# A change to a kernel

A Trainium2 kernel in raw Bass. Each change is traced through the code before it is run; then its result is given, and at the end why.

## The inputs

The reference program's inputs, by name, type and shape:

~~~text
L0_attn_x: float32 [16, 256, 128]
L0_attn_in_proj_w: float32 [772, 128]
L0_attn_conv_w: float32 [512, 4]
L0_attn_conv_b: float32 [512]
L0_attn_dt_bias: float32 [4]
L0_attn_A_log: float32 [4]
L0_attn_D: float32 [4]
L0_attn_norm_w: float32 [256]
L0_attn_out_proj_w: float32 [128, 256]
L0_attn_ln_w: float32 [128]
L0_attn_ln_b: float32 [128]
L0_ffn_w_q: float32 [128, 512]
L0_ffn_w_k: float32 [128, 512]
L0_ffn_w_gate: float32 [128, 64]
L0_ffn_value_experts: float32 [8, 8, 128, 64]
L0_ffn_output_experts: float32 [8, 8, 64, 128]
L1_attn_Wq: float32 [128, 128]
L1_attn_bq: float32 [128]
L1_attn_Wk: float32 [128, 128]
L1_attn_bk: float32 [128]
L1_attn_Wv: float32 [128, 128]
L1_attn_bv: float32 [128]
L1_attn_gamma: float32 [128]
L1_attn_beta: float32 [128]
L1_ffn_phi: float32 [128, 64, 32]
L1_ffn_W: float32 [64, 128, 128]
L1_ffn_b: float32 [64, 128]
~~~

## The kernel

This version passes the check below. Parts that the changes do not touch are left out, as marked.

~~~python
# ... lines 1 to 5 stand in the diff
F32R = mybir.dt.float32r
BF16 = mybir.dt.bfloat16
I32 = mybir.dt.int32
ALU = mybir.AluOpType
ACT = mybir.ActivationFunctionType
AX = mybir.AxisListType
NB, L, D = 16, 256, 128
P = 128
C = L // P
NH, HD = 4, 64
DI = NH * HD
NCH = (DI + 2 * D) // P
TAPS = 4
EPS = 1e-5
# ... lines 20 to 27 left out
NX, NS = 64, 32
S = NX * NS
SB = S // P
# ... lines 31 to 37 left out
def wait(eng, sem, value):
    if not isinstance(value, int) or value > 0:
        eng.wait_ge(sem, value)
# ... lines 41 to 56 left out
def build(nc, x, xT, in_wT, conv_w, conv_b, dt_bias, A_log, Dh, norm_w, out_wT, ln_w, ln_b,
# ... lines 58 to 61 left out
    x3T_dram = nc.dram_tensor("x3_T", (D, NB * L), F32, kind="Internal").ap()
    ctx = ExitStack()
    with ctx:
        x3_stored = ctx.enter_context(nc.semaphore("x3_stored"))
        token_blocks(nc, ctx, x, xT, in_wT, conv_w, conv_b, dt_bias, A_log, Dh, norm_w, out_wT, ln_w, ln_b,
                     w_q, w_k, w_gate, v_exp, o_exp, WqkvT, bq, bk, bv, gamma, beta,
                     ident, causal, neg_blocks, strict_low, upper, head_of, rot, cosT, sinT, w8,
                     x3_dram, x3T_dram, x3_stored)
        soft_experts(nc, ctx, x3_dram, x3T_dram, x3_stored, phi, W, b_exp, ident, out)
def row(ap, n):
    return ap.rearrange("(a n) -> a n", a=1).to_broadcast([P, n])
def token_blocks(nc, kept, x, xT, in_wT, conv_w, conv_b, dt_bias, A_log, Dh, norm_w, out_wT, ln_w, ln_b,
                 w_q, w_k, w_gate, v_exp, o_exp, WqkvT, bq, bk, bv, gamma, beta,
                 ident, causal, neg_blocks, strict_low, upper, head_of, rot, cosT, sinT, w8,
                 x3_dram, x3T_dram, x3_stored):
    with ExitStack() as ctx:
        def sb(name, shape, dt=F32):
            return ctx.enter_context(nc.sbuf_tensor(name, [P] + shape, dt))
        def sem(name):
            return kept.enter_context(nc.semaphore(name))
        id_f = sb("id_f", [P])
# ... lines 83 to 95 left out
        in_w = sb("in_w", [2 * DI + 2 * D + NH])
# ... lines 97 to 135 left out
        sp = sb("sp", [TT, NH])
# ... lines 137 to 139 left out
        xt_in = sb("xt_in", [2, L])
# ... lines 141 to 155 left out
        st = sb("st", [DI])
        inter = sb("inter", [NH, HD])
        tz = sb("tz", [C, DI])
        sz = sb("sz", [C, DI])
        ya = sb("ya", [C, DI])
        yg = sb("yg", [C, DI])
        sq = sb("sq", [DI])
# ... lines 163 to 168 left out
        x1H = sb("x1H", [2, L], F32R)
# ... lines 170 to 212 left out
        bank = [ctx.enter_context(nc.psum_tensor(f"bk{i}", [P, C, 512], F32)) for i in (0, 2)]
        ps_v = bank
        ps_s = [bank[k // 2][:, k % 2, :] for k in range(SCB)]
        ps_o = ctx.enter_context(nc.psum_tensor("ps_o", [P, C, 512], F32))
        ps_a = ctx.enter_context(nc.psum_tensor("ps_a", [P, 512], F32))
        ps_c = ctx.enter_context(nc.psum_tensor("ps_c", [P, 512], F32))
# ... lines 219 to 227 left out
        names = """a_step a_xbc_ps a_cin a_conv a_th a_xbc a_z_ps a_tz a_sz a_am a_seg_ps a_lx a_mx a_xt_ps a_xd
            a_bg_ps a_btok a_ep a_gm a_xst a_st_ps a_st a_int_ps a_int a_y_ps a_y a_yg a_sq a_yt_ps a_yt
            a_op_ps a_r a_xb a_n a_x1t_ps a_x1h a_x1l a_x1
            b_g_ps b_eg b_gate b_oht_ps b_oht b_qk_ps b_qk b_v_ps b_v0 b_v b_vg b_s_ps b_max b_p b_pt_ps b_pt
            b_pv b_rg b_on b_ot_ps b_ot b_m_ps b_mo b_oe b_oa b_oat_ps b_r b_x2t_ps b_x2t
# ... lines 233 to 235 left out
        norms = {n: {k: sem(f"{n}_{k}") for k in ("moments", "rstd", "rows")}
                 for n in ("rms", "ln1", "ln2", "lnB", "lnC", "lnD")}
        nbuf = {n: (sb(f"{n}_st", [C, 6]), sb(f"{n}_mv", [C, 2]), sb(f"{n}_v", [C]), sb(f"{n}_h", [C]),
                    sb(f"{n}_y", [C]), sb(f"{n}_t", [C])) for n in norms}
        CONSTS = [(id_f, ident), (causal_s, causal), (negb_f, neg_blocks), (low_s, strict_low), (upp_s, upper),
# ... lines 241 to 255 left out
        def var_of(n):
            return nbuf[n][1][:, :, 1] if n != "rms" else ssq[:]
# ... lines 258 to 266 left out
        def rsqrt(pool, n, b, scale, eps, source, per):
            _, _, v, h, y, t = nbuf[n]
            newton(pool, wait_apart, norms[n]["rstd"], RSQRT_OPS * b, (source, per * b + per), var_of(n), scale, eps,
                   v, h, y, t)
        def scale_rows(dve, n, src, dst, b):
            wait(dve, norms[n]["rstd"], RSQRT_OPS * (b + 1))
            for c in range(C):
                dve.tensor_scalar(dst[:, c, :], src[:, c, :], nbuf[n][1][:, c, 0:1], rstd_of(n)[:, c:c + 1],
                                  ALU.subtract, ALU.mult).then_inc(norms[n]["rows"], 1)
        block = ctx.enter_context(nc.Block())
        @block.sync
        def _(sp):
# ... lines 279 to 287 left out
            def load(b, u):
# ... lines 289 to 294 left out
                sp.dma_start(xt_in[:, u, :], xT[:, bass.ds(b * L, L)]).then_inc(x_in_sem[u], 16)
                sp.dma_start(x_in[:, u, :, :], x[bass.ds(b * L, L), :].rearrange("(c p) d -> p c d", p=P)
                             ).then_inc(x_in_sem[u], 16)
            def store(b):
# ... lines 299 to 306 left out
                sp.dma_start(x3T_dram[:, bass.ds(b * L, L)], x3T[:]).then_inc(x3_stored, 16)
# ... lines 308 to 319 left out
        def _(pe):
# ... lines 321 to 324 left out
            def a_xbc(b, u, r, half):
                if half == 0:
                    wait(pe, x_in_sem[u], 32 * (r + 1))
                    wait(pe, q["a_y"], b)
                else:
                    wait(pe, q["a_cin"], 2 * b + 1)
                for j in range(2):
                    ch = DI + (2 * half + j) * P
                    last = pe.matmul(ps_a[:, j * L:(j + 1) * L], in_w[:, ch:ch + P], xt_in[:, u, :],
                                     start=True, stop=True, skip_group_check=True)
                last.then_inc(q["a_xbc_ps"], 1)
            def a_z(b, u):
                wait(pe, q["a_cin"], 2 * b + 2)
                wait(pe, q["a_x1h"], b)
                wait(pe, q["a_x1l"], b)
                for c in range(C):
                    last = pe.matmul(ps_a[:, c * DI:(c + 1) * DI], xt_in[:, u, c * P:(c + 1) * P], in_w[:, 0:DI],
# ... lines 342 to 351 left out
            def a_xt(b):
                wait(pe, q["a_xbc"], b + 1)
                wait(pe, q["a_lx"], C * b + 2)
                for c in range(C):
                    for j in range(2):
                        last = pe.transpose(ps_a[:, c * DI + j * P:c * DI + (j + 1) * P],
                                            xbc[:, j, c * P:(c + 1) * P], id_f[:])
                last.then_inc(q["a_xt_ps"], 1)
            def a_bg(b):
                wait(pe, q["a_xd"], 2 * b + 2)
                pe.transpose(ps_a[:, 0:P], xbc[:, 2, 0:P], id_f[:])
# ... lines 363 to 367 left out
            def a_state(b):
# ... lines 369 to 372 left out
                pe.matmul(ps_a[:, 0:DI], btok[:], xst[:].rearrange("p h d -> p (h d)"),
                          start=True, stop=True, skip_group_check=True).then_inc(q["a_st_ps"], 1)
            def a_inter(b):
                wait(pe, q["a_st"], b + 1)
                pe.matmul(ps_a[:, DI:2 * DI], xbc[:, 3, P:2 * P], st[:],
                          start=True, stop=True, skip_group_check=True).then_inc(q["a_int_ps"], 1)
            def a_y(b):
                wait(pe, q["a_mx"], C * b + C)
                wait(pe, q["a_int"], 2 * b + 1)
                for c in range(C):
                    for h in range(NH):
                        last = pe.matmul(ps_a[:, c * DI + h * HD:c * DI + (h + 1) * HD], mx[:, c, h, :],
                                         xd[:, c, h, :], start=True, stop=True, skip_group_check=True)
                last.then_inc(q["a_y_ps"], 1)
            def a_yt(b, more):
                wait(pe, q["a_yg"], b + 1)
                if more:
                    wait(pe, q["a_cin"], 2 * b + 4)
                for j in range(2):
                    for c in range(C):
                        last = pe.transpose(ps_a[:, j * L + c * P:j * L + (c + 1) * P],
                                            yg[:, c, j * P:(j + 1) * P], id_f[:])
                last.then_inc(q["a_yt_ps"], 1)
            def a_op(b):
                wait(pe, q["a_yt"], b + 1)
                for c in range(C):
                    for j in range(2):
                        last = pe.matmul(ps_a[:, c * D:(c + 1) * D], yT[:, j, c * P:(c + 1) * P], out_w[:, j, :],
                                         start=(j == 0), stop=(j == 1), skip_group_check=True)
                last.then_inc(q["a_op_ps"], 1)
            def a_x1t(b, u):
                wait(pe, q["a_x1"], b + 1)
                for c in range(C):
                    last = pe.transpose(ps_a[:, c * P:(c + 1) * P], x1[:, u, c, :], id_f[:])
                last.then_inc(q["a_x1t_ps"], 1)
            def b_gates(b, u):
                wait(pe, q["a_x1h"], b + 1)
                wait(pe, q["a_x1l"], b + 1)
                wait(pe, q["b_r"], b)
                for c in range(C):
                    cols = slice(c * P, (c + 1) * P)
                    last = mm3(ps_o[:, 1, c * 64:c * 64 + 64], x1H[:, u, cols], x1L[:, u, cols], wgH[:], wgL[:])
                last.then_inc(q["b_g_ps"], 1)
            def b_qk(b, u, hp):
                wait(pe, q["b_mo"], NE * b)
                bankq = ps_v[hp // 2][:, hp % 2, :]
                pe_cols = slice(hp * P, (hp + 1) * P)
                mm3(bankq[:, 0:L], wqH[:, pe_cols], wqL[:, pe_cols], x1H[:, u, :], x1L[:, u, :])
                mm3(bankq[:, L:2 * L], wkH[:, pe_cols], wkL[:, pe_cols], x1H[:, u, :], x1L[:, u, :]
                    ).then_inc(q["b_qk_ps"], 1)
            def b_values(b, u, e):
                if e < 2:
                    wait(pe, q["b_qk"], HP * b + 2 * e + 2)
                elif e == 2:
                    wait(pe, q["b_v0"], b + 1)
                else:
                    wait(pe, q["b_v"], (NE - 1) * b + e - 2)
                for c in range(C):
                    cols = slice(c * P, (c + 1) * P)
                    last = mm3(ps_v[e % 2][:, c, :], x1H[:, u, cols], x1L[:, u, cols], veH[:, e, :], veL[:, e, :])
                last.then_inc(q["b_v_ps"], 1)
            def b_oht(b):
                wait(pe, q["b_gate"], 7 * b + 7)
                wait(pe, q["b_x2t"], b)
                pe.transpose(ps_o[:, 1, P:2 * P], oh[:].rearrange("p c h e -> p (c h e)"), id_f[:]
# ... lines 438 to 451 left out
            def b_turn(b, h):
# ... lines 453 to 455 left out
                for k in range(3):
                    last = pe.transpose(ps_v[1][:, 1, k * P:(k + 1) * P], pr[:, h % 2, k, :], id_f[:])
# ... lines 458 to 470 left out
            def b_ot(b):
                for c in range(C):
                    wait(pe, q["b_on"], C * b + c + 1)
                    for hp in range(HP):
                        last = pe.transpose(ps_v[0][:, hp // 2, (hp % 2) * L + c * P:(hp % 2) * L + (c + 1) * P],
                                            on[:, c, hp * P:(hp + 1) * P], id_f[:])
                last.then_inc(q["b_ot_ps"], 1)
            def b_mask(b, e):
# ... lines 479 to 481 left out
                elif e == 1:
                    wait(pe, q["b_ot"], b + 1)
                else:
                    wait(pe, q["b_mo"], NE * b + e - 1)
                for hp in range(HP):
                    for c in range(C):
                        rows = slice(64 * c, 64 * c + 64)
                        last = pe.matmul(ps_v[k][:, c, hp * P:(hp + 1) * P],
                                         pick[rows, hp, e, :, :].rearrange("p a k -> p (a k)"), ohT[rows, :],
                                         start=True, stop=True, skip_group_check=True)
                last.then_inc(q["b_m_ps"], 1)
            def b_out(b, e):
                wait(pe, q["b_mo"], NE * b + e + 1)
                for hp in range(HP):
                    last = pe.matmul(ps_o[:, 0, 0:L], oe[:, hp, e, :], mo[:, e % 2, hp, :],
                                     start=(e == 0 and hp == 0), stop=(e == NE - 1 and hp == HP - 1),
                                     skip_group_check=True)
                last.then_inc(q["b_oe"], 1)
            def b_oat(b):
                wait(pe, q["b_oa"], b + 1)
                for c in range(C):
                    last = pe.transpose(ps_o[:, 1, c * P:(c + 1) * P], oa[:, c * P:(c + 1) * P], id_f[:])
                last.then_inc(q["b_oat_ps"], 1)
            def b_x2t(b, u, more):
                wait(pe, norms["lnB"]["rows"], C * (b + 1))
                if more:
                    wait(pe, q["b_eg"], b + 2)
                for c in range(C):
                    last = pe.transpose(ps_o[:, 1, L + c * P:L + (c + 1) * P], x2[:, u, c, :], id_f[:])
# ... lines 511 to 529 left out
            def c_krt(b):
                wait(pe, q["c_qr"], 3 * b + 3)
                for c in range(C):
                    last = pe.transpose(ps_c[:, c * P:(c + 1) * P], qr[:, 1, c * P:(c + 1) * P], id_f[:])
# ... lines 534 to 549 left out
            def c_x3t(b):
                wait(pe, q["c_x3"], b + 1)
                for c in range(C):
                    last = pe.transpose(ps_c[:, c * P:(c + 1) * P], x3[:, c, :], id_f[:])
                last.then_inc(q["c_x3t_ps"], 1)
            pe.wait_ge(x_all_in, 16)
            pe.wait_ge(ready, READY)
            for n in range(TT):
                last = pe.matmul(ps_a[:, n * NH:(n + 1) * NH], x_all[:, n * P:(n + 1) * P],
                                 in_w[:, 2 * DI + 2 * D:2 * DI + 2 * D + NH], start=True, stop=True,
                                 skip_group_check=True)
            last.then_inc(dt_ps, 1)
            pe.wait_ge(prep, PREP)
            pe.wait_ge(prep_act, PREP_ACT)
            pe.wait_ge(oe_in, 16)
            pe.wait_ge(soft, 1)
# ... lines 566 to 578 stand in the diff
                    if b:
                        b_values(t - 1, 1 - u, e)
                    if c and e == 0:
                        b_x2t(t - 2, u, b)
                    if c and e == 1:
                        c_qk(t - 2, u)
                    if a and e in (0, 1):
                        a_seg(t, e)
                    if a and e == 3:
                        a_xt(t)
                    if a and e == 5:
                        a_bg(t)
                    if a and e == 7:
                        a_state(t)
                    if c and e == 2:
# ... lines 594 to 600 stand in the diff
                    b_scores(t - 1, 0)
                    b_scores(t - 1, 1)
                for h in range(HB):
                    if b and h < HB - 2:
                        b_scores(t - 1, h + 2)
                    if c and h == 0:
                        c_kv(t - 2)
                    if a and h == 1:
# ... lines 609 to 615 stand in the diff
                    if b:
                        b_turn(t - 1, h)
                        if h >= 1:
                            b_pv(t - 1, h - 1)
                if b:
                    b_pv(t - 1, HB - 1)
                if more:
                    a_xbc(t + 1, 1 - u, r1, 1)
                if a:
# ... lines 625 to 633 stand in the diff
                    if b:
                        b_out(t - 1, e)
                    if c and e == 2:
                        c_x3t(t - 2)
                    if a and e == 6:
                        a_x1t(t, u)
            for half in range(2):
                a_xbc(0, 0, 0, half)
            slot(0, 0, True, False, False, True)
            slot(0, 1, True, True, False, True)
            with pe.Fori(1, NB // 2 - 1) as pair:
                for u in range(2):
                    slot(pair, u, True, True, True, True)
            slot(NB // 2 - 1, 0, True, True, True, True)
# ... lines 648 to 651 left out
        def _(act):
            def copy(dst, src):
                return nc.scalar.activation(dst, src, ACT.Copy)
            def a_cin(b, half):
                wait(act, q["a_xbc_ps"], 2 * b + half + 1)
                wait(act, q["a_conv"], NCH * TAPS * b)
# ... lines 658 to 664 left out
            def a_th(b):
                wait(act, q["a_conv"], NCH * TAPS * (b + 1))
# ... lines 667 to 680 left out
            def a_st(b):
                wait(act, q["a_st_ps"], b + 1)
                wait(act, q["a_int_ps"], b)
                copy(st[:], ps_a[:, 0:DI]).then_inc(q["a_st"], 1)
            def a_sq(b):
                wait(act, q["a_yg"], b + 1)
                for c in range(C):
                    if c == 1:
                        wait(act, q["a_sq"], C * b + 1)
                    nc.scalar.activation(sq[:], yg[:, c, :], ACT.Square, scale=0.5, accum_out=ssq[:, c:c + 1]
                                         ).then_inc(q["a_sq"], 1)
# ... lines 692 to 695 left out
            def a_x1h(b, u):
                wait(act, q["a_x1t_ps"], b + 1)
                wait(act, q["b_v_ps"], NE * (b - 1))
                copy(x1H[:, u, :], ps_a[:, 0:L]).then_inc(q["a_x1h"], 1)
            def b_eg(b):
                wait(act, q["b_g_ps"], b + 1)
                wait(act, q["b_gate"], 7 * b)
                nc.scalar.activation(eg[:].rearrange("p c h e -> p (c h e)"), ps_o[:, 1, 0:P], ACT.Exp, scale=-1.0
                                     ).then_inc(q["b_eg"], 1)
            def b_qk(b, hp):
                wait(act, q["b_qk_ps"], HP * b + hp + 1)
                wait(act, q["b_s_ps"], HB * b)
                copy(qk[:, hp, :, :].rearrange("p a n -> p (a n)"), ps_v[hp // 2][:, hp % 2, :]
# ... lines 709 to 717 left out
            def b_probs(b, h):
                wait(act, q["b_max"], 3 * HB * b + 3 * h + 3)
# ... lines 720 to 735 left out
            def b_ot(b):
                wait(act, q["b_ot_ps"], b + 1)
                wait(act, q["b_mo"], NE * b)
                copy(oT[:].rearrange("p (a b) n -> p a (b n)", a=2), ps_v[0][:]).then_inc(q["b_ot"], 1)
# ... lines 740 to 754 left out
                copy(kr[:].rearrange("p c d -> p (c d)"), ps_c[:, 0:L]).then_inc(q["c_kr"], 1)
            def c_x3t(b):
                wait(act, q["c_x3t_ps"], b + 1)
                wait(act, x3_stored, 32 * b)
                copy(x3T[:], ps_c[:, 0:L]).then_inc(q["c_x3t"], 1)
            act.wait_ge(ready, READY)
            copy(wqH[:], wq_f[:]).then_inc(prep_act, 1)
            copy(wkH[:], wk_f[:]).then_inc(prep_act, 1)
            copy(wgH[:], wg_f[:]).then_inc(prep_act, 1)
            copy(veH[:].rearrange("p e n -> p (e n)"), ve_f[:]).then_inc(prep_act, 1)
            nc.scalar.activation(ea[:], alog[:], ACT.Exp).then_inc(prep_act, 1)
            act.wait_ge(soft, 2)
            nc.scalar.activation(su[:], sa[:], ACT.Exp, scale=-1.0).then_inc(soft_act, 1)
            def slot(r, u, a, b, c, more):
# ... lines 769 to 779 stand in the diff
                    b_x2t(t - 2, u)
                for e in range(NE):
                    if b and e == 0:
                        b_v0(t - 1)
                    if a and e == 0:
                        a_lx(t, 0)
                    if c and e == 0:
                        c_gelu(t - 2)
                    if a and e == 1:
                        a_lx(t, 1)
                    if a and e == 5:
                        a_btok(t)
                    if c and e == 6:
                        c_kr(t - 2)
                if b:
                    b_oht(t - 1)
                if b:
                    b_probs(t - 1, 0)
                for h in range(HB):
                    if b and h < HB - 1:
                        b_probs(t - 1, h + 1)
                    if b:
# ... lines 802 to 810 stand in the diff
                if a:
                    a_yt(t)
                if b:
                    b_ot(t - 1)
                if c:
                    c_x3t(t - 2)
                if more:
                    a_th(t + 1)
                if a:
                    a_x1h(t, u)
            for half in range(2):
                a_cin(0, half)
            a_th(0)
            slot(0, 0, True, False, False, True)
# ... lines 825 to 833 left out
        def _(dve):
# ... lines 835 to 839 left out
            def a_conv(b, half, taps=range(TAPS)):
                if half == 0:
                    wait(dve, q["a_th"], b)
                    wait(dve, q["a_xbc"], b)
                wait(dve, q["a_cin"], 2 * b + half + 1)
                n0 = NCH * TAPS * b + 2 * TAPS * half
                for k in taps:
                    for j in range(2):
                        ch = 2 * half + j
                        tap = TAPS - 1 - k
                        if k == 0:
                            ins = V.tensor_scalar(cacc[:, ch, :], cin[:, ch, tap:tap + L], cw[:, ch, tap:tap + 1],
                                                  cb[:, ch:ch + 1], ALU.mult, ALU.add)
                        else:
                            wait(dve, q["a_conv"], n0 + 2 * (k - 1) + j + 1)
                            ins = V.scalar_tensor_tensor(cacc[:, ch, :], cin[:, ch, tap:tap + L],
                                                         cw[:, ch, tap:tap + 1], cacc[:, ch, :], ALU.mult, ALU.add)
                        ins.then_inc(q["a_conv"], 1)
# ... lines 858 to 891 left out
            def a_int(b):
                wait(dve, q["a_int_ps"], b + 1)
                wait(dve, q["a_ep"], b + 1)
                V.tensor_tensor(inter[:], ps_a[:, DI:2 * DI].rearrange("p (h d) -> p h d", h=NH),
# ... lines 896 to 898 left out
            def a_y(b):
                wait(dve, q["a_y_ps"], b + 1)
                wait(dve, q["a_int"], 2 * b + 2)
                V.tensor_tensor(ya[:].rearrange("p c n -> p (c n)"), ps_a[:], xD[:].rearrange("p c h d -> p (c h d)"),
                                ALU.add).then_inc(q["a_y"], 1)
                wait(dve, q["a_y"], b + 1)
                wait(dve, q["a_sq"], C * b)
                wait(dve, q["a_yt_ps"], b)
                V.tensor_tensor(yg[:], ya[:], sz[:], ALU.mult).then_inc(q["a_yg"], 1)
            def a_res(b, u):
                V_r = rstd_of("rms")
                wait(dve, norms["rms"]["rstd"], RSQRT_OPS * (b + 1))
                wait(dve, q["a_op_ps"], b + 1)
                V.tensor_scalar(V_r[:], V_r[:], 0.5, None, ALU.mult).then_inc(norms["rms"]["rows"], 1)
                wait(dve, norms["rms"]["rows"], b + 1)
# ... lines 914 to 930 left out
            def a_ln2(b, u):
                wait(dve, norms["lnB"]["rows"], C * (b - 1))
                wait(dve, norms["ln2"]["rstd"], RSQRT_OPS * (b + 1))
                for c in range(C):
                    ins = V.tensor_scalar(x1[:, u, c, :], na[:, c, :], nbuf["ln2"][1][:, c, 0:1],
                                          rstd_of("ln2")[:, c:c + 1], ALU.subtract, ALU.mult)
                ins.then_inc(q["a_x1"], 1)
            def a_x1l(b, u):
                wait(dve, q["a_x1h"], b + 1)
                V.tensor_tensor(x1L[:, u, :], ps_a[:, 0:L], x1H[:, u, :].bitcast(F32), ALU.subtract
                                ).then_inc(q["a_x1l"], 1)
            def b_gate(b):
                k = 7 * b
                n = q["b_gate"]
                wait(dve, q["b_eg"], b + 1)
# ... lines 946 to 977 left out
            def b_max(b, h):
                n, k = q["b_max"], 3 * HB * b + 3 * h
                wait(dve, q["b_s_ps"], HB * b + h + 1)
                if h >= SCB:
                    wait(dve, q["b_p"], 2 * HB * b + 2 * (h - SCB + 1))
                V.tensor_reduce(r3[:, h % SCB, :], ps_s[h % SCB][:, 0:3 * P].rearrange("p (a b) -> p a b", a=3),
                                AX.X, ALU.max).then_inc(n, 1)
                wait(dve, n, k + 1)
                V.tensor_scalar(n3[:, h % SCB, :], r3[:, h % SCB, :], -SCALE, None, ALU.mult).then_inc(n, 1)
                wait(dve, n, k + 2)
                V.tensor_tensor(n3[:, h % SCB, 1:2], n3[:, h % SCB, 1:2], n3[:, h % SCB, 2:3], ALU.min).then_inc(n, 1)
# ... lines 989 to 1000 left out
            def b_mo(b, e):
                wait(dve, q["b_m_ps"], NE * b + e + 1)
                if e == 0:
                    wait(dve, q["b_ot"], b + 1)
# ... lines 1005 to 1067 left out
            def c_x3(b):
                wait(dve, norms["lnD"]["rstd"], RSQRT_OPS * (b + 1))
                wait(dve, x3_stored, 32 * b)
                for c in range(C):
                    ins = V.tensor_scalar(x3[:, c, :], n2[:, c, :], nbuf["lnD"][1][:, c, 0:1],
                                          rstd_of("lnD")[:, c:c + 1], ALU.subtract, ALU.mult)
                ins.then_inc(q["c_x3"], 1)
            dve.wait_ge(ready, READY)
            V.tensor_copy(id_b[:], id_f[:]).then_inc(prep, 1)
# ... lines 1077 to 1084 left out
            V.tensor_tensor(idfold[:], id_f[:, 0:64], id_f[:, 64:128], ALU.add).then_inc(prep, 1)
            dve.wait_ge(prep, 10)
            for hp in range(HP):
                ins = V.tensor_copy(pick[:, hp, :, :, :],
                                    idfold[:, 2 * hp * NE:2 * (hp + 1) * NE].rearrange("p (a e) -> p e a", a=2)
                                    .unsqueeze(3).to_broadcast([P, NE, 2, DH]))
            ins.then_inc(prep, 1)
            for n, (lo, full, hi) in enumerate(((wqL, wq_f, wqH), (wkL, wk_f, wkH), (wgL, wg_f, wgH))):
                dve.wait_ge(prep_act, n + 1)
                V.tensor_tensor(lo[:], full[:], hi[:].bitcast(F32), ALU.subtract).then_inc(prep, 1)
            dve.wait_ge(prep_act, 4)
            V.tensor_tensor(veL[:].rearrange("p e n -> p (e n)"), ve_f[:],
                            veH[:].rearrange("p e n -> p (e n)").bitcast(F32), ALU.subtract).then_inc(prep, 1)
# ... lines 1098 to 1127 left out
            def slot(r, u, a, b, c, more):
                t = 2 * r + u
                if c:
                    b_res(t - 2, u)
                if a:
                    a_steps(t)
                if b:
                    b_gate(t - 1)
                if a:
                    a_sz(t)
                if c:
                    b_x2(t - 2, u)
                for e in range(NE):
                    if b and e >= 1:
                        b_v(t - 1, e)
                    if a and e == 4:
                        a_xd(t)
# ... lines 1145 to 1151 stand in the diff
                    if c and e == 5:
# ... lines 1153 to 1160 stand in the diff
                    if a and h == 0:
                        a_mx(t)
                    if c and h == 0:
# ... lines 1164 to 1177 stand in the diff
                    a_res(t, u)
                for e in range(NE):
                    if b:
                        b_mo(t - 1, e)
                    if c and e == 0:
                        c_x3(t - 2)
                    if more and e == 1:
                        a_conv(t + 1, 1, (0, 1))
                    if a and e == 2:
                        a_ln1(t)
                    if more and e == 3:
                        a_conv(t + 1, 1, (2, 3))
                    if a and e == 5:
                        a_ln2(t, u)
                if a:
                    a_x1l(t, u)
                if more:
                    a_xbc(t + 1)
            for half in range(2):
                a_conv(0, half)
# ... lines 1198 to 1208 left out
        def _(pool):
# ... lines 1210 to 1215 left out
                                    channel_multiplier=-1).then_inc(q["a_am"], 1)
            def c_km(b):
                wait_apart(pool, (q["c_g"], 2 * (b + 1)), (q["c_out_ps"], b))
                G.tensor_scalar(km[:], ks[:], 1.0 / L, SHIFT, ALU.mult, ALU.add).then_inc(q["c_km"], 1)
                wait_apart(pool, (q["c_km"], 2 * b + 1))
                G.tensor_scalar(kmh[:], h16[:], km[:], None, ALU.mult).then_inc(q["c_km"], 1)
            pool.wait_ge(ready, READY)
            pool.wait_ge(prep, PREP)
            def slot(r, u, a, b, c):
                t = 2 * r + u
                if c:
                    rsqrt(pool, "lnB", t - 2, 1.0, EPS, norms["lnB"]["moments"], 2 * C)
                if a:
                    a_am(t)
# ... lines 1230 to 1238 stand in the diff
            slot(0, 1, True, True, False)
            with pool.Fori(1, NB // 2) as pair:
                for u in range(2):
                    slot(pair, u, True, True, True)
            slot(NB // 2, 0, False, True, True)
            slot(NB // 2, 1, False, False, True)
def soft_experts(nc, kept, x3_dram, x3T_dram, x3_stored, phi, W, b_exp, ident, out):
    y_dram = nc.dram_tensor("y_slots", (SB * NS, NB * XB * D), F32, kind="Internal").ap()
    y_stored = [kept.enter_context(nc.semaphore(f"y_stored{u}")) for u in range(2)]
# ... lines 1248 to 1254 stand in the diff
            dispatch(nc, ctx, kept, shared, x3_dram, x3T_dram, phi, W, b_exp, ident, y_dram, y_stored)
        with ExitStack() as ctx:
            combine(nc, ctx, kept, shared, x3_dram, x3T_dram, y_dram, out)
def dispatch(nc, ctx, kept, shared, x3_dram, x3T_dram, phi, W, b_exp, ident, y_dram, y_stored):
    def sb(name, shape, dt=F32):
# ... lines 1260 to 1266 stand in the diff
    w = sb("d_w", [2, XB, D])
    bx = sb("d_bx", [SB * XB * D])
    mp = sb("d_mp", [BK, P])
    mxb = sb("d_mxb", [P])
    nH = sb("d_nH", [P], F32R)
    nL = sb("d_nL", [P], F32R)
    ex = sb("d_ex", [2, C, BK, BB, P])
    sm = sb("d_sm", [P])
    sr = sb("d_sr", [P])
    slot_s = sb("d_slot", [XB, BK, BB, NS])
    ys = sb("d_ys", [2, BK, XB, D])
    lg = ctx.enter_context(nc.psum_tensor("d_lg", [P, BK, BB, P], F32))
    sl = ctx.enter_context(nc.psum_tensor("d_sl", [P, BK, BB, P], F32))
    ready = sem("d_ready")
    late = sem("d_late")
    x_in = [sem(f"d_x_in{c}") for c in range(C)]
    id_half = sem("d_id_half")
# ... lines 1284 to 1286 left out
    block = ctx.enter_context(nc.Block())
    READY = 16 * 2
    @block.sync
    def _(sp):
        sp.dma_start(phf[:], phi).then_inc(ready, 16)
        for c in range(C):
            sp.dma_start(xtf[:, :, c, :], x3T_dram.rearrange("p (b c t) -> p b c t", c=C, t=P)[:, :, c, :]
                         ).then_inc(x_in[c], 16)
        sp.dma_start(id_f[:], ident).then_inc(ready, 16)
# ... lines 1296 to 1299 left out
            wait(sp, q["ys_ps"], BK * (s - 1))
            sp.dma_start(w[:, u, :, :], W[:, bass.ds(s * XB, XB), :]).then_inc(w_in[u], 16)
        def store(s, u):
            for v in (BK * (s + 1), s * NS):
                sp.compute_val(v)
            sp.wait_ge(ready, READY)
            wait(sp, q["y"], BK * (s + 1))
            for i in range(BB):
                batches = slice(i * BK * XB * D, (i + 1) * BK * XB * D)
                sp.dma_start(y_dram[bass.ds(s * NS, NS), batches],
                             ys[i * NS:(i + 1) * NS, u, :, :, :].rearrange("n k j e -> n (k j e)")
                             ).then_inc(y_stored[u], 16)
        load(0, 0)
        load(1, 1)
# ... lines 1314 to 1320 stand in the diff
                store(2 * pair + u - 2, u)
        for u in range(2):
            store(SB - 2 + u, u)
        for u in range(2):
            sp.wait_ge(y_stored[u], 16 * BB * (SB // 2))
    @block.tensor
    def _(pe):
        def logits(s, c):
            g = C * s + c
            cols = bass.ds(s * P, P)
            for k in range(BK):
                wait(pe, q["ex"], BK * (g - 1) + k + 1 if not isinstance(g, int) or g else 0)
                for i in range(BB):
                    b = BK * i + k
                    last = pe.matmul(lg[:, k, i, :], xtf[:, b, c, :], phf[:, cols], start=(i == 0), stop=False,
                                     skip_group_check=True)
                last.then_inc(q["lg_ps"], 1)
        def subtract(s, c):
# ... lines 1339 to 1361 left out
        def block_of(r, u):
# ... lines 1363 to 1368 left out
            subtract(s, 0)
# ... lines 1370 to 1378 left out
            subtract(s, 1)
# ... lines 1380 to 1382 left out
        pe.wait_ge(id_half, 1)
# ... lines 1384 to 1398 left out
    def _(act):
# ... lines 1400 to 1404 left out
                    wait(act, q["slot_ps"], BK * (g - 3) if not isinstance(s, int) or s >= 2 else 0)
                nc.scalar.activation(ex[:, u, c, k, :, :], lg[:, k, :, :], ACT.Exp).then_inc(q["ex"], 1)
        def slots(s, ks):
            for k in ks:
                wait(act, q["slot_ps"], BK * (C * s + 1) + k + 1)
                wait(act, q["ys_ps"], BK * (s - 1) + k + 1 if not isinstance(s, int) or s else 0)
                nc.scalar.activation(slot_s[:, :, k, :, :], sl[:, k, :, :].rearrange("p b (j n) -> p j b n", j=XB),
                                     ACT.Copy).then_inc(q["slot"], 1)
        def outputs(s, u, r, ks):
            for k in ks:
                wait(act, q["ys_ps"], BK * s + k + 1)
                if k == 0:
                    wait(act, y_stored[u], 16 * BB * r)
# ... lines 1418 to 1424 stand in the diff
            if not known or s >= 2:
                outputs(s - 2, u, r - 1, (0, 1))
                slots(s - 2, (2, 3))
            exps(s, u, 0)
            if not known or s >= 2:
                outputs(s - 2, u, r - 1, (2, 3))
            exps(s, u, 1)
            if not known or s >= 1:
                slots(s - 1, (0, 1))
        for r in range(2):
            for u in range(2):
                block_of(r, u)
        with act.Fori(2, SB // 2) as pair:
# ... lines 1438 to 1446 left out
    def _(dve):
        V = nc.vector
        def greatest(g):
# ... lines 1450 to 1461 left out
            V.scalar_tensor_tensor(nL[:], mxb[:], -1.0, nH[:].bitcast(F32), ALU.mult, ALU.subtract
                                   ).then_inc(q["max"], 1)
        def scaled(g, u, c):
            wait(dve, q["ex"], BK * (g + 1))
            wait(dve, q["mult"], g)
            V.tensor_reduce(sm[:], ex[:, u, c, :, :, :].rearrange("p k b s -> p s (k b)"), AX.X, ALU.add
                            ).then_inc(q["sum"], 1)
            wait(dve, q["sum"], 2 * g + 1)
            V.reciprocal(sr[:], sm[:]).then_inc(q["sum"], 1)
            wait(dve, q["sum"], 2 * g + 2)
            e = ex[:, u, c, :, :, :].rearrange("p k b s -> p (k b) s")
            V.tensor_tensor(e, e, sr[:].unsqueeze(1).to_broadcast([P, NB, P]), ALU.mult).then_inc(q["mult"], 1)
        def block_of(s, u):
            greatest(C * s)
            if not isinstance(s, int) or s:
                scaled(C * s - 1, 1 - u, 1)
# ... lines 1478 to 1484 stand in the diff
            for u in range(2):
                block_of(2 * pair + u, u)
        scaled(C * SB - 1, 1, 1)
    @block.gpsimd
    def _(pool):
        def bias(s, u):
            for k in range(BK):
                pool.compute_val(BK * s + k + 1)
            pool.compute_val(s * XB * D)
            for k in range(BK):
                pool.wait_ge(late, 32)
                wait(pool, q["ys"], BK * s + k + 1)
                y = ys[:, u, k, :, :].rearrange("p j e -> p (j e)")
                pool.tensor_tensor(y, y, bx[:, bass.ds(s * XB * D, XB * D)], ALU.add).then_inc(q["y"], 1)
        pool.wait_ge(late, 32)
        bias(0, 0)
        bias(1, 1)
        with pool.Fori(1, SB // 2) as pair:
            for u in range(2):
                bias(2 * pair + u, u)
def combine(nc, ctx, kept, shared, x3_dram, x3T_dram, y_dram, out):
    def sb(name, shape, dt=F32):
# ... lines 1507 to 1513 stand in the diff
    yb = sb("e_yb", [2, SB, D])
    mxt = sb("e_mxt", [1])
    nmx = sb("e_nmx", [1])
    pr = sb("e_pr", [2, SB, P])
    prT = sb("e_prT", [SB, P])
    rs = sb("e_rs", [2])
    rr = sb("e_rr", [2])
    rx = sb("e_rx", [C, D])
    stt = sb("e_st", [C, 6])
    mv = sb("e_mv", [C, 2])
    v, h, y, t = (sb(f"e_n{k}", [C]) for k in range(4))
    xo = sb("e_xo", [2, C, D])
    lg = ctx.enter_context(nc.psum_tensor("e_lg", [P, 4, 512], F32))
    tp = [ctx.enter_context(nc.psum_tensor(f"e_tp{k}", [P, 512], F32)) for k in range(3)]
    po = ctx.enter_context(nc.psum_tensor("e_po", [P, 512], F32))
# ... lines 1529 to 1531 left out
    block = ctx.enter_context(nc.Block())
    LOADS = 16 * (1 + XB)
    def wait_apart(eng, *waits):
        for _, value in waits:
            eng.compute_val(value)
        eng.wait_ge(xt_in[0], 16)
# ... lines 1538 to 1540 left out
    def _(sp):
        def rows(b):
            return x3_dram[bass.ds(b * L, L), :].rearrange("(c p) d -> p c d", p=P)
        def load_xt(b, u):
            for value in (C * (b - 1), b * L):
                sp.compute_val(value)
            sp.wait_ge(xt_in[0], 16)
            wait(sp, q["lg_ps"], C * (b - 1))
            sp.dma_start(xtf[:, u, :], x3T_dram[:, bass.ds(b * L, L)]).then_inc(xt_in[u], 16)
        def load(b, u):
            for value in (C * (b - 1), b * L) + tuple(b * (XB * D) + j * D for j in range(XB)):
                sp.compute_val(value)
            sp.wait_ge(xt_in[0], 16)
# ... lines 1554 to 1558 left out
        def store(b, u):
            for value in (C * (b + 1), b * L):
                sp.compute_val(value)
            sp.wait_ge(xt_in[0], 16)
# ... lines 1563 to 1577 left out
    def _(pe):
        def logits(b, u, c):
# ... lines 1580 to 1583 left out
            for k in range(4):
                part = slice(k * 512, (k + 1) * 512)
                pe.matmul(lg[:, k, :], xtH[:, u, cols], phH[:, part], start=True, stop=False, skip_group_check=True)
                pe.matmul(lg[:, k, :], xtH[:, u, cols], phL[:, part], start=False, stop=False,
                          skip_group_check=True)
                last = pe.matmul(lg[:, k, :], xtL[:, u, cols], phH[:, part], start=False, stop=True,
                                 skip_group_check=True)
            last.then_inc(q["lg_ps"], 1)
        def weigh(n, u, c):
            wait(pe, q["pr"], n + 1)
            for k in range(4):
# ... lines 1595 to 1598 left out
                for j in range(4):
                    last = pe.transpose(tp[k % 3][:, j * P:(j + 1) * P], pr[:, c, 4 * k + j, :], id_f[:])
# ... lines 1601 to 1624 left out
    def _(act):
        def split(b, u, r):
            wait(act, xt_in[u], 16 * (r + 1))
            wait(act, q["lg_ps"], C * (b - 1))
            nc.scalar.activation(xtH[:, u, :], xtf[:, u, :], ACT.Copy).then_inc(q["xh"], 1)
# ... lines 1630 to 1635 left out
        def turned(n, ks):
            for k in ks:
                wait(act, q["tp_ps"], 4 * n + k + 1)
                wait(act, q["out_ps"], n)
                nc.scalar.activation(prT[:, 4 * k:4 * k + 4, :].rearrange("p a s -> p (a s)"), tp[k % 3][:],
                                     ACT.Copy).then_inc(q["tp"], 1)
        def batch(r, u, first=False, more=True):
# ... lines 1643 to 1646 left out
            if more:
# ... lines 1648 to 1657 left out
        batch(NB // 2 - 1, 1, more=False)
        turned(TT - 1, range(4))
    @block.vector
    def _(dve):
        V = nc.vector
        def split(b, u):
            wait(dve, q["xh"], b + 1)
            wait(dve, q["lg_ps"], C * (b - 1))
            V.tensor_tensor(xtL[:, u, :], xtf[:, u, :], xtH[:, u, :].bitcast(F32), ALU.subtract
# ... lines 1667 to 1685 left out
        def norm(b, u, r):
            wait(dve, q["rstd"], RSQRT_OPS * (b + 1))
            wait(dve, stored[u], 16 * r)
            for c in range(C):
                V.tensor_scalar(xo[:, u, c, :], rx[:, c, :], mv[:, c, 0:1], y[:, c:c + 1], ALU.subtract, ALU.mult
                                ).then_inc(q["rows"], 1)
        def batch(r, u, first=False, more=True):
            b = 2 * r + u
            greatest(C * b)
            if more:
# ... lines 1696 to 1709 left out
        batch(NB // 2 - 1, 1, more=False)
# ... lines 1711 to 1713 left out
    def _(pool):
        pool.wait_ge(xt_in[0], 16)
        def batch(b):
            newton(pool, wait_apart, q["rstd"], RSQRT_OPS * b, (q["moments"], 2 * C * (b + 1)),
                   mv[:, :, 1], 1.0, EPS, v, h, y, t)
# ... lines 1719 to 1723 left out
def constants():
    import numpy as np
# ... lines 1726 to 1743 left out
    return dict(ident=ident, causal=causal, neg_blocks=neg, strict_low=strict, upper=causal, head_of=head_of,
                rot=rot, cosT=cosT, sinT=sinT, w8=w8)
def layout(d):
    import numpy as np
    x = np.asarray(d["L0_attn_x"]).reshape(NB * L, D)
    wq, wk, wv = (np.asarray(d[f"L1_attn_W{n}"]).T for n in "qkv")
    a = dict(
# ... lines 1751 to 1764 left out
        phi=np.asarray(d["L1_ffn_phi"]).reshape(D, S),
# ... lines 1766 to 1769 left out
def kernel(**inputs):
    import numpy as np
    import concourse.bacc as bacc
    from concourse.bass_utils import run_bass_kernel_spmd
# ... lines 1774 to 1781 left out
~~~

## The check

Each version is built for the chip and then run in the instruction-level simulator with its race detector on. The run must end, and the outputs must be finite and agree with the reference within bounds. A version can fail by a data race, a semaphore race, a deadlock, NaN or inf, wrong values, a read of memory that it has not written, or a refusal by the build. The simulator fills memory that was never written with NaN and refuses most reads of bytes that still belong to an earlier tile.

## Change 1, to the kernel above

~~~diff
--- before.py
+++ after.py
@@ -1,5 +1,4 @@
 from contextlib import ExitStack
-from types import SimpleNamespace
 import concourse.bass as bass
 from concourse import mybir
 F32 = mybir.dt.float32
@@ -566,13 +565,13 @@
             def slot(r, u, a, b, c, more):
                 t = 2 * r + u
                 r1 = r + u
-                if c:
-                    b_oat(t - 2)
-                if b:
-                    b_gates(t - 1, 1 - u)
                 for k in range(HP):
                     if b:
                         b_qk(t - 1, 1 - u, k)
+                    if c and k == 0:
+                        b_oat(t - 2)
+                    if b and k == 1:
+                        b_gates(t - 1, 1 - u)
                     if a and k == 1:
                         a_z(t, u)
                 for e in range(NE):
@@ -594,7 +593,7 @@
                         c_v(t - 2, u)
                     if c and e == 4:
                         c_rot(t - 2)
-                    if c and e == 6:
+                    if c and e == 7:
                         c_krt(t - 2)
                 if b:
                     b_oht(t - 1)
@@ -609,7 +608,7 @@
                         a_inter(t)
                     if a and h == 3:
                         a_y(t)
-                    if more and h == 5:
+                    if more and h == 4:
                         a_xbc(t + 1, 1 - u, r1, 0)
                     if c and h == 3:
                         c_out(t - 2)
@@ -625,9 +624,10 @@
                     a_yt(t, more)
                 if b:
                     b_mask(t - 1, 0)
-                    b_ot(t - 1)
                 if a:
                     a_op(t)
+                if b:
+                    b_ot(t - 1)
                 for e in range(NE):
                     if b and e < NE - 1:
                         b_mask(t - 1, e + 1)
@@ -769,11 +769,11 @@
                 t = 2 * r + u
                 if c:
                     b_oa(t - 2)
-                if b:
-                    b_eg(t - 1)
                 for k in range(HP):
                     if b:
                         b_qk(t - 1, k)
+                    if b and k == 1:
+                        b_eg(t - 1)
                     if a and k == 1:
                         a_tz(t)
                 if c:
@@ -802,9 +802,9 @@
                         b_pt(t - 1, h)
                     if a and h == 0:
                         a_st(t)
-                    if more and h == 5:
+                    if more and h == 4:
                         a_cin(t + 1, 0)
-                    if a and h == 6:
+                    if a and h == 5:
                         a_sq(t)
                 if more:
                     a_cin(t + 1, 1)
@@ -1145,7 +1145,7 @@
                         a_xst(t)
                     if a and e == 6:
                         a_gm(t)
-                    if c and e == 1:
+                    if c and e == 2:
                         c_q(t - 2)
                     if c and e == 3:
                         c_v(t - 2)
@@ -1153,8 +1153,8 @@
                         c_qr(t - 2)
                 if b:
                     b_max(t - 1, 0)
+                    b_max(t - 1, 1)
                     b_vg(t - 1)
-                    b_max(t - 1, 1)
                 for h in range(HB):
                     if b and h < HB - 2:
                         b_max(t - 1, h + 2)
@@ -1164,14 +1164,16 @@
                         c_kv(t - 2)
                     if a and h == 1:
                         a_int(t)
+                    if a and h == 3:
+                        a_y(t)
                     if c and h == 3:
                         c_res(t - 2, u)
-                    if a and h == 4:
-                        a_y(t)
-                    if c and h == 5:
+                    if more and h == 5:
+                        a_conv(t + 1, 0, (0, 1))
+                    if more and h == 6:
+                        a_conv(t + 1, 0, (2, 3))
+                    if c and h == 7:
                         c_ln(t - 2)
-                    if more and h == 7:
-                        a_conv(t + 1, 0)
                 if b:
                     b_on(t - 1)
                 if a:
@@ -1230,9 +1232,11 @@
                 if c:
                     c_km(t - 2)
                     rsqrt(pool, "lnC", t - 2, 1.0, 1e-12, norms["lnC"]["moments"], 2 * C)
+                if a:
+                    rsqrt(pool, "rms", t, 1.0 / DI, EPS, q["a_sq"], C)
+                if c:
                     rsqrt(pool, "lnD", t - 2, 1.0, EPS, norms["lnD"]["moments"], 2 * C)
                 if a:
-                    rsqrt(pool, "rms", t, 1.0 / DI, EPS, q["a_sq"], C)
                     rsqrt(pool, "ln1", t, 1.0, EPS, norms["ln1"]["moments"], 2 * C)
                     rsqrt(pool, "ln2", t, 1.0, EPS, norms["ln2"]["moments"], 2 * C)
             slot(0, 0, True, False, False)
@@ -1248,7 +1252,7 @@
     with ExitStack() as outer:
         def sb(name, shape, dt=F32):
             return outer.enter_context(nc.sbuf_tensor(name, [P] + shape, dt))
-        shared = SimpleNamespace(id_f=sb("d_id", [P]), phf=sb("d_phf", [S]), phH=sb("d_phH", [S], F32R),
+        shared = dict(id_f=sb("d_id", [P]), phf=sb("d_phf", [S]), phH=sb("d_phH", [S], F32R),
                                  phL=sb("d_phL", [S], F32R), xtf=sb("e_xtf", [2, L]),
                                  xt_in=[kept.enter_context(nc.semaphore(f"e_xt_in{u}")) for u in range(2)])
         with ExitStack() as ctx:
@@ -1260,7 +1264,7 @@
         return ctx.enter_context(nc.sbuf_tensor(name, [P] + shape, dt))
     def sem(name):
         return kept.enter_context(nc.semaphore(name))
-    id_f, phf = shared.id_f, shared.phf
+    id_f, phf = shared["id_f"], shared["phf"]
     id_r = sb("d_idr", [P], F32R)
     xtf = sb("d_xtf", [NB, C, P])
     xs = sb("d_xs", [TT, D])
@@ -1314,7 +1318,7 @@
         sp.dma_start(xs[:], x3_dram.rearrange("(n p) d -> p n d", p=P)).then_inc(late, 16)
         sp.dma_start(bx[:], row(b_exp, S * D // NS)).then_inc(late, 16)
         for u in range(2):
-            sp.dma_start(shared.xtf[:, u, :], x3T_dram[:, u * L:(u + 1) * L]).then_inc(shared.xt_in[u], 16)
+            sp.dma_start(shared["xtf"][:, u, :], x3T_dram[:, u * L:(u + 1) * L]).then_inc(shared["xt_in"][u], 16)
         with sp.Fori(1, SB // 2) as pair:
             for u in range(2):
                 load(2 * pair + u, u)
@@ -1418,7 +1422,7 @@
                 nc.scalar.activation(ys[:, u, k, :, :], sl[:, k, :, :], ACT.Copy).then_inc(q["ys"], 1)
         act.wait_ge(ready, READY)
         nc.scalar.activation(id_r[:], id_f[:], ACT.Copy).then_inc(id_half, 1)
-        nc.scalar.activation(shared.phH[:], phf[:], ACT.Copy).then_inc(id_half, 1)
+        nc.scalar.activation(shared["phH"][:], phf[:], ACT.Copy).then_inc(id_half, 1)
         def block_of(r, u):
             s = 2 * r + u
             known = isinstance(s, int)
@@ -1478,7 +1482,7 @@
             greatest(C * s + 1)
             scaled(C * s, u, 0)
         dve.wait_ge(id_half, 2)
-        V.tensor_tensor(shared.phL[:], phf[:], shared.phH[:].bitcast(F32), ALU.subtract).then_inc(id_half, 1)
+        V.tensor_tensor(shared["phL"][:], phf[:], shared["phH"][:].bitcast(F32), ALU.subtract).then_inc(id_half, 1)
         block_of(0, 0)
         block_of(1, 1)
         with dve.Fori(1, SB // 2) as pair:
@@ -1507,7 +1511,7 @@
         return ctx.enter_context(nc.sbuf_tensor(name, [P] + shape, dt))
     def sem(name):
         return kept.enter_context(nc.semaphore(name))
-    id_f, phH, phL, xtf, xt_in = shared.id_f, shared.phH, shared.phL, shared.xtf, shared.xt_in
+    id_f, phH, phL, xtf, xt_in = shared["id_f"], shared["phH"], shared["phL"], shared["xtf"], shared["xt_in"]
     xtH = sb("e_xtH", [2, L], F32R)
     xtL = sb("e_xtL", [2, L], F32R)
     xs = sb("e_xs", [2, C, D])
~~~

### Trace

1. The diff, hunk by hunk.
   - The import of SimpleNamespace goes. Later `shared` becomes a dict with keys id_f, phf, phH, phL, xtf, xt_in.
   - PE slot head: `b_oat` and `b_gates` (both `ps_o[:, 1]`) move from before the `b_qk` loop into it. `b_oat` now follows `b_qk` 0 and `b_gates` follows `b_qk` 1.
   - PE `c_krt` moves from e 6 to e 7 (`ps_c`).
   - PE `a_xbc` half 0 moves from h 5 to h 4 (`ps_a`).
   - PE `b_ot` moves behind `a_op`.
   - ACT: `b_eg` moves behind `b_qk` 1, `a_cin` to h 4, `a_sq` to h 5.
   - DVE: `c_q` to e 2; `b_max` 1 before `b_vg`; `a_y` to h 3; `a_conv` half 0 split over h 5 and 6; `c_ln` to h 7.
   - Pool: rms `rsqrt` before lnD.
   - The other hunks replace `shared.x` by `shared["x"]`.

2. The dict. Every use printed in the diff takes an existing key: `shared["id_f"]` and `shared["phf"]` in `dispatch`, `shared["xtf"][:, u, :]`, `shared["xt_in"][u]`, `shared["phH"]`, `shared["phL"]`, and the tuple in `combine`. Shapes and allocation order do not change. This part is only a spelling.

3. PE slot head. The old order for b was `b_gates(t - 1, 1 - u)`, then `b_qk(t - 1, 1 - u, k)`. `b_gates` contains `wait(pe, q["a_x1h"], b + 1)` and `wait(pe, q["a_x1l"], b + 1)`. `b_qk` contains only `wait(pe, q["b_mo"], NE * b)`, yet it reads `x1H[:, u, :]` and `x1L[:, u, :]`. Question: what orders these reads in `b_qk` 0 after their writes, now that `b_gates` comes later?

4. First trip, t = 1 (`slot(0, 1, True, True, False, True)`), so b = 0 and the buffer index is 1 - u = 0. The PE stream before it is slot 0. Its last loop gives only `a_x1t(0, 0)` at e 6, since b and c are false; e 7 issues nothing. Slot 1 then opens with k = 0 and `b_qk(0, 0, 0)`. The wait value is NE * 0 = 0, and the helper `wait` emits nothing for an integer 0. The mm3 products into `ps_v[0][:, 0, 0:L]` follow directly and read `x1H[:, 0, :]` and `x1L[:, 0, :]`.

5. The writers. ACT `a_x1h(0, 0)` waits `a_x1t_ps` >= 1, then does `copy(x1H[:, u, :], ps_a[:, 0:L]).then_inc(q["a_x1h"], 1)`. DVE `a_x1l(0, 0)` waits `a_x1h` >= 1 and writes `x1L[:, u, :]`. Both start only after the PE transposes have completed. PE is not held for either: the Trainium skill's overview says engines run their own instruction streams and synchronise only through semaphores. Thus PE reads while or before ACT writes, and nothing orders the pair.

6. Could another wait cover it? `b_oat` is absent in slot 1, since c is false. `a_z(1, 1)` has `wait(pe, q["a_x1h"], b)` with b = 1, and the same for `a_x1l`, which is exactly block 0's pair. But it stands at `k == 1`, after `b_qk` 0 and `b_qk` 1 and after `b_gates`. So two `b_qk` calls are uncovered. The reverse direction is no help either: `a_x1h(0)` waits `b_v_ps` >= NE * (-1), which emits nothing. The helper mm3 is left out, but it takes only operands, with no block number or semaphore passed.

7. A middle trip, t = 5, b = 4, buffer 0. `b_qk(4, 0, 0)` waits `b_mo` >= NE * 4, so DVE has finished `b_mo(3, NE - 1)`. In DVE's slot 4 the order is the `b_mo(t - 1, e)` loop, then `a_x1l(t, u)` with t = 4. So the awaited increment comes before the write of `x1L` for block 4. ACT's `a_x1h(4)` runs after its `b_ot`, `c_x3t` and `a_th`, and signals nothing `b_qk` waits for. The read may take block 2's values or a half-written buffer. The gap recurs in every slot with b, the last one included.

8. What is hit in slot 1? `x1H` and `x1L` hold nothing yet, so the values may be the fill. The defect itself is a pair of accesses with no ordering, PE read against ACT write and PE read against DVE write, which a race detector sees as soon as the second access comes.

9. The `ps_o` moves. `b_gates` keeps `wait(pe, q["b_r"], b)`, so block t - 2's residual has read the `b_oat` output before bank 1 is overwritten. ACT's order `b_oa`, `b_qk` 0, `b_qk` 1, `b_eg` matches PE's `b_qk` 0, `b_oat`, `b_qk` 1, `b_gates`; no cycle appears there.

10. `a_xbc` half 0 at h 4: `wait(pe, q["a_y"], b)` with b = t + 1 needs `a_y(t)`, which DVE now issues at h 3, after PE's own `a_y` at h 3. ACT `a_cin` at h 4 follows. ACT `a_sq` at h 5 needs `a_yg` t + 1, given in the same DVE `a_y`. These close.

11. The split `a_conv`: half 0 with taps (0, 1) then (2, 3). `n0 + 2 * (k - 1) + j + 1` for k = 2 needs n0 + 3 and n0 + 4, which tap 1 supplies. Half 1 comes only in the e loop, so the count stays in order. `a_cin` >= 2(t + 1) + 1 comes from ACT at h 4, before DVE's h 5 needs it.

12. `b_ot` behind `a_op`: it writes `ps_v[0]` and still waits `b_on`; `a_op` waits `a_yt` from ACT, which issues `a_yt` before its `b_ot`. No cycle. Pool's rms before lnD waits `a_sq`, which needs neither lnD nor c_ln; DVE's `a_res` comes after `c_ln`. The `b_vg` swap rests partly on `b_scores`, whose waits are left out.

13. Weighing. The lost cover on `x1H` and `x1L` is certain in slot 1, because PE has no wait between `a_x1t(0)` and `b_qk(0, 0, 0)`. The forecast is a data race on `x1H` (then `x1L`) between PE and ACT or DVE. The nearest rival is a report of the same read as never-written memory; after that, NaN.

Verdict before the run: it fails with a data race (chance of passing: 3 in 100).

### Result

The version read memory that it had not written, or went out of bounds.

~~~text
RuntimeError: Attempt to read data for sbuf tensor x1H (id: 92) accessed memory that's uninitialized
~~~

## Trying a fix

Steps 3 to 6 found this fault. The message names only `x1H`: in slot 1, `b_qk(0, 0, 0)` reads it before any `a_x1h` write, so the report is uninitialized data rather than the forecast race. The id 92 is a tensor number.

~~~diff
--- before.py
+++ after.py
@@ -414,4 +414,7 @@
                 last.then_inc(q["b_g_ps"], 1)
             def b_qk(b, u, hp):
+                if hp == 0:
+                    wait(pe, q["a_x1h"], b + 1)
+                    wait(pe, q["a_x1l"], b + 1)
                 wait(pe, q["b_mo"], NE * b)
                 bankq = ps_v[hp // 2][:, hp % 2, :]
~~~

PE now waits for both halves of block t - 1 before the first `b_qk` product, and its later reads follow in the same stream. The writers end slot t - 1 on ACT and DVE and need nothing from PE's slot t, so no cycle appears. The waits add no increment, so no count shifts. The remaining risk is a second fault among the other moves, whose waits are partly left out; a pass is likely. Chance of passing: 88 in 100.

The patched version passed the check.

The run confirms that the waits on `a_x1h` and `a_x1l` remove the failure and that the remaining moves pass together; no hunk was tested alone, and the patched version was not run on a chip. It cures the fault, gives up no part of the change and adds only order that the reads need. The forecast's "The writers end slot t - 1 on ACT and DVE" is false for DVE: `a_xbc(t + 1)` follows `a_x1l(t, u)` there.

## Why change 1 failed

A read of what another engine writes needs a wait, its own or an earlier one in the reading engine's stream, that can pass only after the write has completed. In the kernel before the change, `b_gates` ran ahead of the `b_qk` loop in each slot, so its waits on both halves also covered `b_qk`, which has none on them.

A chip could be harmed: the Trainium skill's overview says engines run in parallel and synchronise only through semaphores. PE could multiply stale contents, in later blocks also those of block b - 2 (not run).

The trace in hindsight. Steps 3 to 7 found the cause; the kind of failure was misjudged in steps 8 and 13. Step 8 said that the race detector sees the pair "as soon as the second access comes". It did not ask what the check does at the first access. In slot 1 PE reaches its read before ACT's first write: the `copy` waits on `a_x1t_ps`, given by the transposes just before, and PE has no wait after them. No earlier block has filled the buffer, so the first event is a read of unwritten bytes, which the check lists as its own failure. Step 13 ranked that only as "the nearest rival". Had buffer 0 been written before, as from block 2 on, the race reading would have been the likelier one.

Step 12 left the `b_vg` swap open; the patched version keeps that swap and passes.

To carry over. When a block that carries waits is moved behind another reader of the same buffer on the same engine, check whether that reader's own waits, or those that still stand ahead of it in the stream, can pass only after the writes. On the first trip, where nothing has yet written the buffer and the read is reached before the write, expect the read of unwritten memory, for a matmul operand such as `x1H` here, to be reported before a race.
